# A change to a kernel

A Trainium2 kernel in raw Bass. Each change is traced through the code before it is run; then its result is given, and at the end why.

## The inputs

From the reference program:

~~~python
kernel_name = 'mk_adaln_ffn_d1_seqx_r8_67c5cd'
~~~

The reference program's inputs, by name, type and shape:

~~~text
x: float32 [64, 32, 512]
cond_512: float32 [64, 64]
L0_cond_weights: float32 [4, 32, 32, 3]
L0_cond_biases: float32 [4, 32]
L0_cond_mod_w: float32 [4, 32, 64]
L0_cond_mod_b: float32 [4, 32]
L0_ffn_lora_A: float32 [8, 16, 512]
L0_ffn_lora_B: float32 [8, 512, 16]
L0_ffn_W: float32 [512, 512]
L0_ffn_bias: float32 [512]
L0_ffn_lora_weights: float32 [8]
~~~

## The kernel

This version passes the check below. Parts that the changes do not touch are left out, as marked.

~~~python
from contextlib import ExitStack
import numpy as np
import concourse.bass as bass
from concourse import mybir
F32 = mybir.dt.float32
F32R = mybir.dt.float32r
ALU = mybir.AluOpType
ACT = mybir.ActivationFunctionType
B, C, L = 64, 32, 512
LAYERS, K, STYLE = 4, 3, 64
RANKS = 128
P = 128
POS = P // C
J = L // POS
OCT = 8
QUAD = 4
NOCT = B // OCT
HALVES = OCT // QUAD
TAPS = 6
SCALE = 1.0 / float(np.sqrt(C * K ** 2))
LORA_SCALE = 32 / 16
EPS = 1e-8
SPLIT = [(1, 0), (0, 1), (0, 0)]
BLUR = [1 / 8, 3 / 8, 3 / 8, 1 / 8]
W0T, W2T, W1F, W0F, W1T, W2F, W3F = range(7)
def build(nc, wpack, style, cols, lora_a, lora_b, wt, bias, x_blocks, x_edges, x_rows, out):
    ctx = ExitStack()
    with ctx:
        def sb(name, shape, dtype=F32):
            return ctx.enter_context(nc.sbuf_tensor(name, shape, dtype))
        def pair(name, shape):
            return [sb(f"{name}_hi", shape, F32R), sb(f"{name}_lo", shape, F32R)]
        def pb(name, shape):
            return ctx.enter_context(nc.psum_tensor(name, shape, F32))
        def sem(name):
            return ctx.enter_context(nc.semaphore(name))
        w_sb = sb("w_sb", [P, 7, K * C])
        style_sb = sb("style_sb", [STYLE, LAYERS * P + B])
        cols_sb = sb("cols_sb", [P, 9])
        lora_a_sb = sb("lora_a_sb", [P, J, POS])
# ... lines 41 to 48 left out
        blur3r = sb("blur3r", [P, TAPS * C])
        s0t = sb("s0t", [P, 8 * C])
# ... lines 51 to 55 left out
        s0f = sb("s0f", [P, 12 * C])
        s2f = sb("s2f", [P, 12 * C])
        s1f = sb("s1f", [P, 16 * C])
        s3f = sb("s3f", [P, 10 * C])
        w3_taps = sb("w3_taps", [P, 2, C])
        sty = sb("sty", [P, LAYERS, B])
        sty2 = sb("sty2", [P, LAYERS, B])
        root = sb("root", [P, LAYERS, B])
        root01 = sb("root01", [P, B])
        dem1 = sb("dem1", [P, B])
        dem2 = sb("dem2", [P, B])
        dem3 = sb("dem3", [P, B])
        eps_col = sb("eps_col", [P, 1])
        act_warm = sb("act_warm", [P, 1])
        wsq = sb("wsq", [C, LAYERS, K, POS, C])
        sc_t = sb("sc_t", [P, B])
        sc_v = sb("sc_v", [P, B])
        sc_y0 = sb("sc_y0", [P, B])
        bs_y0 = sb("bs_y0", [P, B])
        bs_v = sb("bs_v", [P, B])
        bs_t = sb("bs_t", [P, B])
        bs_end = sb("bs_end", [P, B])
        out_scale = sb("out_scale", [P, B // QUAD])
        out_const = sb("out_const", [P, B // QUAD])
# ... lines 80 to 82 left out
        full_y0 = sb("full_y0", [P, 2, OCT, C])
# ... lines 84 to 90 left out
        e_t = sb("e_t", [P, 8, B])
# ... lines 92 to 105 left out
        ones = sb("ones", [P, P])
        ps_y = [pb(f"ps_y{h}", [P, L]) for h in range(HALVES)]
        ps_z = [pb(f"ps_z{h}", [P, L]) for h in range(HALVES)]
        ps_av = pb("ps_av", [P, L])
        ps_ay0 = pb("ps_ay0", [P, L])
        ps_h = pb("ps_h", [P, L])
        ps_h4 = pb("ps_h4", [P, L])
        LORA_BANK = [ps_h, ps_h4, ps_y[1], ps_y[0]]
        e_dram = nc.dram_tensor("edge_rows", [2, 2 * POS, B, C], F32, kind="Internal").ap()
        ld_style = sem("ld_style")
        ld_cols = sem("ld_cols")
        ld_w = sem("ld_w")
        ld_xe = sem("ld_xe")
        ld_wt = sem("ld_wt")
# ... lines 120 to 129 left out
        strip_t = sem("strip_t")
        strip_s1t = sem("strip_s1t")
        split_high = sem("split_high")
        split_low = sem("split_low")
        strip_f = sem("strip_f")
# ... lines 135 to 137 left out
        demod_in = sem("demod_in")
        squared = sem("squared")
# ... lines 140 to 144 left out
        dem_mm = sem("dem_mm")
        rooted = sem("rooted")
        lora_mm = sem("lora_mm")
        lora_added = sem("lora_added")
# ... lines 149 to 155 left out
        edge_mm = sem("edge_mm")
        e_stage = sem("e_stage")
# ... lines 158 to 163 left out
        at_ready = sem("at_ready")
# ... lines 165 to 169 left out
        ay0_full = sem("ay0_full")
# ... lines 171 to 185 left out
        block = ctx.enter_context(nc.Block())
        def window(strip, first, n=POS):
            return strip[:, first * C:(first + n) * C]
        def over_c(t, n=C):
            return t.unsqueeze(2).broadcast_to([P, OCT, n])
        def every_other(t, q, k0):
            return t[q, :].rearrange("c (k o) -> c k o", o=C)[:, k0:min(k0 + 5, TAPS):2, :]
        def repeated(kind):
            return w_sb[0:C, kind, :].rearrange("c (k o) -> c k o", o=C).unsqueeze(2).broadcast_to([C, K, POS, C])
        @block.sync
        def _(sp):
            sp.dma_start(style_sb[:, :], style).then_inc(ld_style, 16)
            sp.dma_start(w_sb[:, :, :].rearrange("p k f -> p (k f)"), wpack).then_inc(ld_w, 16)
            sp.dma_start(x_edge[:, :, :], x_edges).then_inc(ld_xe, 16)
            sp.dma_start(w_eff[:, :, :].rearrange("p q o -> p (q o)"), wt).then_inc(ld_wt, 16)
            sp.wait_ge(zeroed, 1)
            for h in range(HALVES):
                sp.dma_start(x_half[h][:, :, 1:1 + J], x_blocks[:, h * QUAD:(h + 1) * QUAD, :]).then_inc(ld_x[h], 16)
            for h in range(HALVES):
                sp.dma_start(r_half[h][:, :], x_rows[h * P:(h + 1) * P, :]).then_inc(ld_r[h], 16)
            def shift_taps(n):
                sp.wait_ge(h_ready, n + 1)
                sp.dma_start(taps[C:P, :, 1, :, :], taps[0:P - C, :, 0, :, :]).then_inc(taps_in, 16)
                sp.dma_start(taps[0:3 * C, 1:3, 3, :, :], taps[C:P, 0:2, 0, :, :]).then_inc(taps_in, 16)
            shift_taps(0)
            sp.wait_ge(e_rows, 1)
            for side in range(2):
                sp.dma_start(e_dram[side].rearrange("k b c -> b k c"),
                             e_out[side * B:(side + 1) * B, :, :].bitcast(F32)
                             .rearrange("b a (q c) -> b (a q) c", q=POS)).then_inc(edge_written, 16)
            def octet(i, last):
                for h in range(HALVES):
                    sp.wait_ge(y_low[h], i + 1)
                    sp.dma_start(y_half[h][0:P:P - 1, :, :, :, :].bitcast(F32).rearrange("s a q b c -> s (a q) (b c)"),
                                 e_dram[:, :, bass.ds(i * OCT + h * QUAD, QUAD), :].rearrange("s k b c -> s k (b c)")
                                 ).then_inc(ends_in[h], 16)
                    if not last:
                        sp.wait_ge(conv_mm[h], i + 1)
                        sp.dma_start(x_half[h][:, :, 1:1 + J],
                                     x_blocks[:, bass.ds((i + 1) * OCT + h * QUAD, QUAD), :]).then_inc(ld_x[h], 16)
                if not last:
                    shift_taps(i + 1)
                for h in range(HALVES):
                    sp.wait_ge(o_ready[h], i + 1)
                    sp.dma_start(out[bass.ds((i * HALVES + h) * P, P), :], o_half[h][:, :]).then_inc(stored[h], 16)
                    if not last:
                        sp.dma_start(r_half[h][:, :],
                                     x_rows[bass.ds(((i + 1) * HALVES + h) * P, P), :]).then_inc(ld_r[h], 16)
            sp.wait_ge(edge_written, 32)
            with sp.Fori(0, NOCT - 1) as i:
                octet(i, False)
            octet(NOCT - 1, True)
            for h in range(HALVES):
                sp.wait_ge(stored[h], 16 * NOCT)
        @block.gpsimd
        def _(pool):
# ... lines 242 to 250 left out
            def low_strip(k):
                full, (high, low) = strips[k]
                pool.wait_ge(split_high, k + 1)
                nc.gpsimd.tensor_tensor(low[:, :], full[:, :], high[:, :].bitcast(F32),
                                        ALU.subtract).then_inc(split_low, 1)
                pool.wait_ge(split_low, k + 1)
            pool.wait_ge(zeroed, 1)
            pool.wait_ge(ld_w, 16)
            def place(strip, kind):
                for p in range(POS):
                    q = slice(p * C, (p + 1) * C)
                    nc.gpsimd.tensor_copy(strip[q, p * C:(p + K) * C], w_sb[q, kind, :]).then_inc(strip_t, 1)
            place(s2t, W2T)
            pool.wait_ge(strip_t, POS)
            pool.wait_ge(ld_xe, 16)
            pool.wait_ge(sty_ready, 1)
            nc.gpsimd.tensor_tensor(e_x[:, :, :], x_edge[:, :, :], sty[:, 0:1, :].broadcast_to([P, 4, B]),
                                    ALU.mult).then_inc(e_in, 1)
            pool.wait_ge(e_in, 1)
            place(s0t, W0T)
            pool.wait_ge(strip_t, 2 * POS)
            for k in range(2):
                nc.gpsimd.tensor_scalar(w1_blur[:, k, :], w_sb[:, W1F, :], 2.0 * BLUR[k], None,
                                        ALU.mult).then_inc(blur1_step, 1)
            pool.wait_ge(blur1_step, 2)
            for j in range(len(BLUR)):
# ... lines 277 to 291 left out
            for q in range(POS):
# ... lines 293 to 295 left out
                pool.wait_ge(w_low, q + 1)
            pool.wait_ge(lora_added, POS)
            for k in range(2):
                nc.gpsimd.tensor_tensor(w_part[:, k, :], w_eff[:, 2 * k, :], w_eff[:, 2 * k + 1, :],
# ... lines 300 to 304 left out
            def octet(i):
                for h in range(HALVES):
                    pool.wait_ge(ld_r[h], 16 * (i + 1))
                    nc.gpsimd.tensor_tensor(r_half[h][:, :], r_half[h][:, :], bias_sb[:, :],
                                            ALU.add).then_inc(r_biased[h], 1)
                    pool.wait_ge(r_biased[h], i + 1)
# ... lines 311 to 313 left out
        def _(act):
            act.dma_start(cols_sb[:, :], cols).then_inc(ld_cols, 16)
            act.dma_start(lora_b_sb[:, :], lora_b).then_inc(ld_lora_b, 16)
            act.dma_start(lora_a_sb[:, :, :].rearrange("r j q -> r (j q)"), lora_a).then_inc(ld_lora_a, 16)
            act.dma_start(bias_sb[:, :], bias.broadcast_to([P, L])).then_inc(ld_bias, 16)
            act.wait_ge(zeroed, 1)
            nc.scalar.activation(act_warm[:, :], eps_col[:, :], ACT.Sqrt)
            act.wait_ge(ld_cols, 16)
            nc.scalar.mul(coef[:, :], cols_sb[:, 8:9], LORA_SCALE).then_inc(coef_ready, 1)
            act.wait_ge(coef_ready, 1)
            act.wait_ge(ld_lora_b, 16)
            nc.scalar.activation(lora_bc[:, :], lora_b_sb[:, :], ACT.Copy, scale=coef[:, 0:1]).then_inc(lora_ready, 1)
            def place(strip, at, src, n):
                for p in range(POS):
                    q = slice(p * C, (p + 1) * C)
                    nc.scalar.activation(strip[q, at(p) * C:(at(p) + n) * C].rearrange("c (k o) -> c k o", o=C),
                                         src(p, q), ACT.Copy).then_inc(strip_f, 1)
            def shift_taps(n):
                act.wait_ge(h_ready, n + 1)
                for q, rows, src, blocks in ((2, slice(64, P), slice(0, 64), slice(0, 3)),
                                             (2, slice(0, 64), slice(64, P), slice(1, 3)),
                                             (3, slice(96, P), slice(0, 32), slice(0, 3)),
                                             (1, slice(0, 32), slice(96, P), slice(1, 3))):
                    before = slice(blocks.start - 1, blocks.stop - 1) if blocks.start else blocks
                    nc.scalar.activation(taps[rows, blocks, q, :, :].rearrange("p g b c -> p g (b c)"),
                                         taps[src, before, 0, :, :].rearrange("p g b c -> p g (b c)"),
                                         ACT.Copy).then_inc(taps_moved, 1)
            def high(full, parts, full_sem, high_sem, n):
                act.wait_ge(full_sem, n + 1)
                nc.scalar.activation(parts[0][:, :, :, :], full[:, :, :, :], ACT.Copy).then_inc(high_sem, 1)
            def high_w(q):
                act.wait_ge(lora_added, q + 1)
                nc.scalar.activation(w_pair[0][:, q, :], w_eff[:, q, :], ACT.Copy).then_inc(w_high, 1)
            act.wait_ge(ld_w, 16)
            place(s0f, lambda p: p + 3, lambda p, q: w_sb[q, W0F, :].rearrange("c (k o) -> c k o", o=C), K)
            act.wait_ge(dem_mm, 1)
            nc.scalar.activation(root[:, 2, :], ps_av[:, 2 * B:3 * B], ACT.Sqrt, bias=eps_col[:, :]).then_inc(rooted, 1)
            act.wait_ge(blur3_ready, 1)
            for p in range(POS):
                q = slice(p * C, (p + 1) * C)
                nc.scalar.activation(w3_taps[q, :, :],
                                     blur3r[q, :].rearrange("c (k o) -> c k o", o=C)[:, 3 - p:6 - p:2, :],
                                     ACT.Copy).then_inc(w3_ready, 1)
            for l, kind in ((3, W3F), (0, W0F), (1, W1T)):
                nc.scalar.activation(wsq[:, l, :, :, :], repeated(kind), ACT.Square).then_inc(squared, 1)
            act.wait_ge(dem_mm, 2)
            nc.scalar.activation(root[:, 0:2, :].rearrange("p l b -> p (l b)"), ps_z[1][:, 0:2 * B],
                                 ACT.Sqrt, bias=eps_col[:, :])
            nc.scalar.activation(root[:, 3, :], ps_z[1][:, 3 * B:4 * B], ACT.Sqrt,
                                 bias=eps_col[:, :]).then_inc(rooted, 1)
            act.wait_ge(blur1r_ready, 1)
            for p in range(POS):
                q = slice(p * C, (p + 1) * C)
                first = {0: -2, 1: -1, 2: -1, 3: 0}[p]
                nc.scalar.activation(s1t[q, (first + 4) * C:(first + 7) * C].rearrange("c (k o) -> c k o", o=C),
                                     every_other(blur1r, q, 4 - p + 2 * first), ACT.Copy).then_inc(strip_s1t, 1)
            act.wait_ge(blur1_step, 2 + len(BLUR))
            place(s1f, lambda p: 2 * p + 2, lambda p, q: blur1[q, :].rearrange("c (k o) -> c k o", o=C), TAPS)
            act.wait_ge(strip_t, POS)
            nc.scalar.activation(s2t_pair[0][:, :], s2t[:, :], ACT.Copy).then_inc(split_high, 1)
            place(s2f, lambda p: p + 3, lambda p, q: w_sb[q, W2F, :].rearrange("c (k o) -> c k o", o=C), K)
            act.wait_ge(strip_t, 2 * POS)
            nc.scalar.activation(s0t_pair[0][:, :], s0t[:, :], ACT.Copy).then_inc(split_high, 1)
            act.wait_ge(strip_s1t, POS)
            nc.scalar.activation(s1t_pair[0][:, :], s1t[:, :], ACT.Copy).then_inc(split_high, 1)
            place(s3f, lambda p: p // 2 + 3, lambda p, q: every_other(blur3r, q, 3 - p + 2 * (p // 2 - 1)), 3)
# ... lines 380 to 385 left out
            high(full_v, a_v, av_full, av_high, 1)
            def octet(i, walk=True, start=True):
                first = isinstance(i, int) and i == 0
                for h in range(HALVES):
                    if h == 0 and walk and not first:
                        high(full_v, a_v, av_full, av_high, i + 1)
                    act.wait_ge(conv_mm[h], i + 1)
                    if not first:
                        act.wait_ge(z_mm[h], i)
                    nc.scalar.activation(y_half[h][:, 0, :, :, :].rearrange("j q b c -> j b q c"),
                                         ps_y[h][:, :].rearrange("j (b q c) -> j b q c", b=QUAD, q=POS),
# ... lines 397 to 409 left out
        def _(dve):
            done = [0]
            def link(ins):
                done[0] += 1
                ins.then_inc(ve, 1)
                dve.wait_ge(ve, done[0])
            V = nc.vector
            dve.wait_ge(ld_w, 16)
            w2 = repeated(W2F)
            V.tensor_tensor(wsq[:, 2, :, :, :], w2, w2, ALU.mult).then_inc(demod_in, 1)
            dve.wait_ge(sty_mm, 1)
            dve.wait_ge(ld_cols, 16)
            for l in range(LAYERS):
                last = V.tensor_scalar(sty[:, l, :], ps_z[0][:, l * B:(l + 1) * B], cols_sb[:, l:l + 1], SCALE,
                                       ALU.add, ALU.mult)
            last.then_inc(sty_ready, 1)
            dve.wait_ge(sty_ready, 1)
            V.tensor_tensor(sty2[:, :, :], sty[:, :, :], sty[:, :, :], ALU.mult).then_inc(demod_in, 1)
            def blur(j, *kernels, signal=None):
                for dst, kind, gain in kernels:
                    part = dst[:, j * C:(j + K) * C]
                    last = V.scalar_tensor_tensor(part, w_sb[:, kind, :], gain * BLUR[j], part, ALU.mult, ALU.add)
                if signal is None:
                    link(last)
                else:
                    last.then_inc(signal, 1)
            dve.wait_ge(zeroed, 1)
            blur(0, (blur3r, W3F, 1.0))
            V.tensor_scalar(bs_end[:, :], sty[:, 2, :], cols_sb[:, 5:6], -2.0 * BLUR[0], ALU.mult, ALU.mult)
            blur(1, (blur3r, W3F, 1.0))
            V.tensor_scalar(bs_v[:, :], sty[:, 2, :], cols_sb[:, 5:6], 2.0, ALU.mult, ALU.mult)
            blur(2, (blur3r, W3F, 1.0))
            V.tensor_scalar(bs_t[:, :], sty[:, 3, :], cols_sb[:, 6:7], None, ALU.mult)
            blur(3, (blur3r, W3F, 1.0), signal=blur3_ready)
            V.tensor_tensor(sc_v[:, :], sty[:, 2, :], sty[:, 1, :], ALU.mult)
            dve.wait_ge(rooted, 1)
            link(V.reciprocal(dem2[:, :], root[:, 2, :]))
            link(V.tensor_tensor(sc_t[:, :], sty[:, 3, :], dem2[:, :], ALU.mult))
            def start_taps(col):
                for slot in range(2):
                    last = V.tensor_tensor(full_t[:, slot, :, :],
                                           w3_taps[:, slot, :].unsqueeze(1).broadcast_to([P, OCT, C]),
                                           over_c(sc_t[:, col]), ALU.mult)
                last.then_inc(at_full, 1)
            def low(full, parts, high_sem, ready, n):
                dve.wait_ge(high_sem, n)
                V.tensor_tensor(parts[1][:, :, :, :], full[:, :, :, :], parts[0][:, :, :, :].bitcast(F32),
                                ALU.subtract).then_inc(ready, 1)
            dve.wait_ge(w3_ready, POS)
            start_taps(slice(0, OCT))
            blur(0, (blur1r, W1T, 2.0))
            dve.wait_ge(rooted, 2)
            V.tensor_tensor(root01[:, :], root[:, 0, :], root[:, 1, :], ALU.mult)
            blur(1, (blur1r, W1T, 2.0))
            blur(2, (blur1r, W1T, 2.0))
            blur(3, (blur1r, W1T, 2.0), signal=blur1r_ready)
            def scale_av(col):
                V.tensor_tensor(full_v[:, :, :, :], ps_av[:, :].rearrange("p (s b c) -> p s b c", s=2, b=OCT),
                                sc_v[:, col].unsqueeze(1).unsqueeze(3).broadcast_to([P, 2, OCT, C]),
                                ALU.mult).then_inc(av_full, 1)
            def scale_ay0(col):
                V.tensor_tensor(full_y0[:, :, :, :], ps_ay0[:, :].rearrange("p (s b c) -> p s b c", s=2, b=OCT),
                                sc_y0[:, col].unsqueeze(1).unsqueeze(3).broadcast_to([P, 2, OCT, C]),
                                ALU.mult).then_inc(ay0_full, 1)
            def scale_h(col):
                V.tensor_tensor(taps[:, 0:2, 0, :, :], ps_h[:, :].rearrange("p (s b c) -> p s b c", s=2, b=OCT),
                                sty[:, 0, col].unsqueeze(1).unsqueeze(3).broadcast_to([P, 2, OCT, C]), ALU.mult)
                V.tensor_tensor(taps[0:C, 2, 0, :, :], ps_h4[0:C, 0:OCT * C].rearrange("p (b c) -> p b c", b=OCT),
                                sty[0:C, 0, col].unsqueeze(2).broadcast_to([C, OCT, C]),
                                ALU.mult).then_inc(h_ready, 1)
            def add_lora(q):
                dve.wait_ge(lora_mm, q + 1)
                dve.wait_ge(ld_wt, 16)
                V.tensor_tensor(w_eff[:, q, :], w_eff[:, q, :], LORA_BANK[q][:, :], ALU.add).then_inc(lora_added, 1)
            dve.wait_ge(av_mm, 1)
            scale_av(slice(0, OCT))
            V.reciprocal(dem1[:, :], root[:, 1, :])
            link(V.reciprocal(sc_y0[:, :], root01[:, :]))
            link(V.tensor_scalar(bs_y0[:, :], dem1[:, :], cols_sb[:, 4:5], None, ALU.mult))
            V.tensor_copy(e_y0[:, 0:7:3, :], bs_y0[:, :].unsqueeze(1).broadcast_to([P, 3, B]))
            dve.wait_ge(edge_mm, 1)
            two = [P, 2, B]
            y0_left, y0_right = e_y0[:, 2:6:3, :], e_y0[:, 1:5:3, :]
            for k, dst in ((0, y0_left), (1, y0_right)):
                last = V.tensor_tensor(dst, ps_y[0][:, 2 * k * B:2 * (k + 1) * B].rearrange("p (k b) -> p k b", b=B),
                                       sc_y0[:, :].unsqueeze(1).broadcast_to(two), ALU.mult)
            link(last)
            for dst in (y0_left, y0_right):
                last = V.tensor_tensor(dst, dst, bs_y0[:, :].unsqueeze(1).broadcast_to(two), ALU.add)
            last.then_inc(e_stage, 1)
            add_lora(0)
            dve.wait_ge(ay0_mm, 1)
            scale_ay0(slice(0, OCT))
            add_lora(1)
            add_lora(2)
            def end_stage(dst, src, scale, shift):
                eight = [P, 8, B]
                link(V.tensor_tensor(dst[:, :, :], src[:, :].rearrange("p (k b) -> p k b", b=B),
                                     scale[:, :].unsqueeze(1).broadcast_to(eight), ALU.mult))
                return V.tensor_tensor(dst[:, :, :], dst[:, :, :], shift[:, :].unsqueeze(1).broadcast_to(eight),
                                       ALU.add)
            dve.wait_ge(edge_mm, 2)
            link(end_stage(e_v, ps_z[0], sc_v, bs_v))
            V.tensor_tensor(e_v[0:C, 0, :], e_v[0:C, 0, :], bs_end[0:C, :], ALU.add)
            V.tensor_tensor(e_v[P - C:P, 7, :], e_v[P - C:P, 7, :], bs_end[P - C:P, :],
                            ALU.add).then_inc(e_stage, 1)
            dve.wait_ge(h_mm, 1)
            dve.wait_ge(taps_zeroed, 1)
            scale_h(slice(0, OCT))
            start_taps(slice(OCT, 2 * OCT))
            add_lora(3)
            dve.wait_ge(edge_mm, 3)
            end_stage(e_t, ps_z[1], sc_t, bs_t).then_inc(e_stage, 1)
            low(full_t, a_t, at_high, at_ready, 1)
            V.reciprocal(dem3[:, :], root[:, 3, :])
            dve.wait_ge(edge_mm, 4)
            link(V.tensor_copy(e_const[:, :], ps_z[0][:, B:2 * B]))
            V.tensor_tensor(e_diff[:, :, :], ps_z[0][:, 0:3 * B].rearrange("p (k b) -> p k b", b=B)[:, 0:3:2, :],
                            e_const[:, :].unsqueeze(1).broadcast_to(two), ALU.subtract).then_inc(e_stage, 1)
            link(V.tensor_tensor(const_rep[:, :], e_const[:, :], dem3[:, :], ALU.mult))
            dve.wait_ge(av_mm, 2)
            scale_av(slice(OCT, 2 * OCT))
            low(full_v, a_v, av_high, av_ready, 1)
            dve.wait_ge(turned_mm, 1)
            link(V.tensor_copy(e_out[:, 0, :], ps_z[1][:, 0:P]))
            V.tensor_tensor(e_out[:, 1, :], ps_z[1][:, 0:P], e_out[:, 0, :].bitcast(F32),
                            ALU.subtract).then_inc(e_rows, 1)
            for r in range(QUAD):
# ... lines 538 to 541 left out
            def copy_w_total():
                dve.wait_ge(wtot_mm, 1)
                V.tensor_copy(w_total[:, :], ps_z[0][:, :]).then_inc(wtot_copied, 1)
                dve.wait_ge(wtot_copied, 1)
            def octet(i, walk=True, start=True):
                def col(n):
                    return slice(n * OCT, (n + 1) * OCT) if isinstance(n, int) else bass.ds(n * OCT, OCT)
                def row(t, h):
                    return t[:, bass.ds(i * HALVES + h, 1)]
                def add_const(h):
                    dve.wait_ge(r_biased[h], i + 1)
                    V.scalar_tensor_tensor(r_half[h][:, :], w_total[:, :], row(out_const, h), r_half[h][:, :],
                                           ALU.mult, ALU.add).then_inc(r_const[h], 1)
                def y_low_part(h):
                    dve.wait_ge(y_high[h], i + 1)
                    V.tensor_tensor(y_half[h][:, 1, :, :, :].rearrange("j q b c -> j b q c"),
                                    ps_y[h][:, :].rearrange("j (b q c) -> j b q c", b=QUAD, q=POS),
                                    y_half[h][:, 0, :, :, :].bitcast(F32).rearrange("j q b c -> j b q c"),
                                    ALU.subtract).then_inc(y_low[h], 1)
# ... lines 561 to 580 left out
                for h in range(HALVES):
# ... lines 582 to 585 left out
                    V.scalar_tensor_tensor(o_half[h][:, :], ps_z[h][:, :], row(out_scale, h), r_half[h][:, :],
                                           ALU.mult, ALU.add).then_inc(o_ready[h], 1)
                    if start and h == 0:
                        low(full_t, a_t, at_high, at_ready, i + 2)
# ... lines 590 to 595 left out
        def _(pe):
            mm = nc.tensor.matmul
            def keep_warm(n):
                for _ in range(n):
                    mm(ps_ay0[:, :], warm[:, 0:P], warm[:, :], start=True, stop=True)
            pe.wait_ge(warm_ready, 1)
            keep_warm(5)
            pe.wait_ge(ld_style, 16)
            for l in range(LAYERS):
                last = mm(ps_z[0][:, l * B:(l + 1) * B], style_sb[:, l * P:(l + 1) * P],
                          style_sb[:, LAYERS * P:], start=True, stop=True)
            last.then_inc(sty_mm, 1)
            def lora(q):
                mm(LORA_BANK[q][:, :], lora_a_sb[:, :, q], lora_bc[:, :],
                   start=True, stop=True).then_inc(lora_mm, 1)
            keep_warm(7)
            pe.wait_ge(demod_in, 2)
            def sum_squares(dst, l):
                for k in range(K):
                    last = mm(dst[:, l * B:(l + 1) * B], wsq[:, l, k, :, :].rearrange("i r o -> i (r o)"),
                              sty2[0:C, l, :], start=(k == 0), stop=(k == K - 1))
                return last
            sum_squares(ps_av, 2).then_inc(dem_mm, 1)
            pe.wait_ge(lora_ready, 1)
            pe.wait_ge(ld_lora_a, 16)
            lora(0)
            def walk(dst, *terms):
                passes = [(strip[pw], first, state[pm], slot) for strip, first, state, slot in terms
                          for pw, pm in (SPLIT if len(strip) == 2 else [(0, 0)])]
                for k, (strip, first, state, slot) in enumerate(passes):
                    last = mm(dst, window(strip, first), state[:, slot, :, :].rearrange("p b c -> p (b c)"),
                              start=(k == 0), stop=(k == len(passes) - 1))
                return last
            one, two = slice(0, OCT * C), slice(OCT * C, 2 * OCT * C)
            def walk_t_to_v(s2t_pair=s2t_pair, a_t=a_t):
                walk(ps_av[:, one], (s2t_pair, 0, a_t, 1))
                walk(ps_av[:, two], (s2t_pair, 2, a_t, 0)).then_inc(av_mm, 1)
            def walk_v_to_y0(s1t_pair=s1t_pair, a_v=a_v):
                walk(ps_ay0[:, one], (s1t_pair, 2, a_v, 0), (s1t_pair, 0, a_v, 1))
                walk(ps_ay0[:, two], (s1t_pair, 6, a_v, 0), (s1t_pair, 4, a_v, 1)).then_inc(ay0_mm, 1)
            def walk_y0_to_x(s0t_pair=s0t_pair, a_y0=a_y0):
                walk(ps_h4[:, one], (s0t_pair, 4, a_y0, 1))
                walk(ps_h[:, one], (s0t_pair, 0, a_y0, 0))
                walk(ps_h[:, two], (s0t_pair, 4, a_y0, 0), (s0t_pair, 0, a_y0, 1)).then_inc(h_mm, 1)
            def accumulate(*terms):
                for k, (dst, w, m) in enumerate(terms):
                    last = mm(dst, w, m, start=(k == 0), stop=(k == len(terms) - 1))
                return last
            def blocks(t, first, n, step=1):
                return t[:, first:first + (n - 1) * step + 1:step, :]
            def banked(ps, first, n, step=1):
                return blocks(ps[:, :].rearrange("p (k b) -> p k b", b=B), first, n, step)
            pe.wait_ge(strip_t, POS)
            pe.wait_ge(at_full, 1)
            walk_t_to_v([s2t], [full_t])
            for n, l in enumerate((3, 0, 1)):
                pe.wait_ge(squared, n + 1)
                last = sum_squares(ps_z[1], l)
            last.then_inc(dem_mm, 1)
            pe.wait_ge(strip_f, POS)
            pe.wait_ge(e_in, 1)
            p0 = ps_y[0]
            accumulate((banked(p0, 0, 4), window(s0f, 4), blocks(e_x, 0, 4)),
                       (banked(p0, 0, 2, 2), window(s0f, 0), blocks(e_x, 1, 2, 2)),
                       (banked(p0, 1, 2, 2), window(s0f, 8), blocks(e_x, 0, 2, 2))).then_inc(edge_mm, 1)
            lora(1)
            pe.wait_ge(av_full, 1)
            pe.wait_ge(strip_s1t, POS)
            walk_v_to_y0([s1t], [full_v])
            pe.wait_ge(e_stage, 1)
            pe.wait_ge(strip_f, 2 * POS)
            p1 = ps_z[0]
            accumulate((banked(p1, 0, 4), window(s1f, 4), blocks(e_y0, 2, 4)),
                       (banked(p1, 1, 3), window(s1f, 12), blocks(e_y0, 0, 3)))
            accumulate((banked(p1, 4, 4), window(s1f, 8), blocks(e_y0, 1, 4)),
                       (banked(p1, 4, 3), window(s1f, 0), blocks(e_y0, 4, 3))).then_inc(edge_mm, 1)
            lora(2)
            pe.wait_ge(ay0_full, 1)
            pe.wait_ge(lora_added, 2)
            walk_y0_to_x([s0t], [full_y0])
            pe.wait_ge(e_stage, 2)
            pe.wait_ge(strip_f, 3 * POS)
            p2 = ps_z[1]
            accumulate((banked(p2, 0, 8), window(s2f, 4), blocks(e_v, 0, 8)),
                       (banked(p2, 0, 3), window(s2f, 0), blocks(e_v, 5, 3)),
                       (banked(p2, 5, 3), window(s2f, 8), blocks(e_v, 0, 3)),
                       (banked(p2, 4, 2), window(s2f, 0), blocks(e_v, 2, 2)),
                       (banked(p2, 2, 2), window(s2f, 8), blocks(e_v, 4, 2)),
                       (banked(p2, 6, 1), window(s2f, 0), blocks(e_v, 1, 1)),
                       (banked(p2, 1, 1), window(s2f, 8), blocks(e_v, 6, 1)),
                       ).then_inc(edge_mm, 1)
            lora(3)
            pe.wait_ge(e_stage, 3)
            pe.wait_ge(strip_f, 4 * POS)
            accumulate(
                       (banked(p1, 0, 3), window(s3f, 4), blocks(e_t, 0, 3)),
                       (banked(p1, 0, 3), window(s3f, 2), blocks(e_t, 5, 3)),
                       (banked(p1, 0, 1), window(s3f, 0), blocks(e_t, 3, 1)),
                       (banked(p1, 1, 1), window(s3f, 0), blocks(e_t, 1, 1)),
                       (banked(p1, 2, 1), window(s3f, 6), blocks(e_t, 4, 1)),
                       (banked(p1, 1, 1), window(s3f, 6), blocks(e_t, 6, 1)),
                       ).then_inc(edge_mm, 1)
            pe.wait_ge(split_low, 3)
            pe.wait_ge(at_ready, 1)
            walk_t_to_v()
            def turn_ends():
                pe.wait_ge(e_stage, 4)
                pe.wait_ge(ident_ready, 1)
                nc.tensor.transpose(ps_z[1][:, 0:P], e_diff[:, :, :].rearrange("p s b -> p (s b)"),
                                    ident[:, :]).then_inc(turned_mm, 1)
            def sum_w():
                pe.wait_ge(wfold_ready, 1)
                mm(ps_z[0][:, :], ones[:, :], w_fold[:, :], start=True, stop=True).then_inc(wtot_mm, 1)
            def convolve(h):
                for b in range(QUAD):
                    s = h * QUAD + b
                    for g in range(3):
                        last = mm(ps_y[h][:, b * P:(b + 1) * P], x_half[h][:, b, g:g + J],
                                  taps[:, g, :, s, :], start=(g == 0), stop=(g == 2))
                last.then_inc(conv_mm[h], 1)
            def feed_forward(h):
                for q in range(POS):
                    for k, (py, pw) in enumerate(SPLIT):
                        last = mm(ps_z[h][:, :], y_half[h][:, py, q, :, :].rearrange("j b c -> j (b c)"),
                                  w_pair[pw][:, q, :], start=(q == 0 and k == 0), stop=(q == POS - 1 and k == 2))
                last.then_inc(z_mm[h], 1)
            def octet(i, last_octet):
                first_octet = isinstance(i, int) and i == 0
                if not last_octet and not first_octet:
                    pe.wait_ge(at_ready, i + 1)
                    walk_t_to_v()
                pe.wait_ge(ld_x[0], 16 * (i + 1))
                pe.wait_ge(taps_in, 32 * (i + 1))
                pe.wait_ge(taps_moved, 4 * (i + 1))
                if first_octet:
                    pe.wait_ge(lora_added, POS)
                convolve(0)
                if first_octet:
                    turn_ends()
                if not last_octet:
                    pe.wait_ge(av_ready, i + 1)
                    walk_v_to_y0()
                pe.wait_ge(ld_x[1], 16 * (i + 1))
                convolve(1)
                if first_octet:
                    sum_w()
                if not last_octet:
                    pe.wait_ge(ay0_ready, i + 1)
                    walk_y0_to_x()
                for h in range(HALVES):
                    pe.wait_ge(ends_in[h], 16 * (i + 1))
# ... lines 747 to 753 left out
            with pe.Fori(1, NOCT - 1) as i:
                octet(i, False)
            octet(NOCT - 1, True)
_OUT = (B, C, L)
def kernel(**inputs):
    import concourse.bacc as bacc
    from concourse.bass_utils import run_bass_kernel_spmd
    a = {k: np.asarray(v) for k, v in inputs.items()}
    w = a["L0_cond_weights"]
    rev = w[:, :, :, ::-1]
    kinds = [w[0].transpose(0, 2, 1), w[2].transpose(0, 2, 1), w[1].transpose(0, 2, 1),
             rev[0].transpose(1, 2, 0), rev[1].transpose(1, 2, 0), rev[2].transpose(1, 2, 0),
             rev[3].transpose(1, 2, 0)]
    wpack = np.tile(np.stack(kinds, 1).reshape(C, 7 * K * C), (POS, 1))
    mod = a["L0_cond_mod_w"].transpose(2, 0, 1)
    mod = np.broadcast_to(mod[:, :, None, :], (STYLE, LAYERS, POS, C)).reshape(STYLE, LAYERS * P)
    style = np.concatenate([mod, a["cond_512"].T], 1)
    lw = np.broadcast_to(a["L0_ffn_lora_weights"][:, None], (8, 16)).reshape(P, 1)
    cols = np.concatenate([np.tile(a["L0_cond_mod_b"].T, (POS, 1)), np.tile(a["L0_cond_biases"].T, (POS, 1)), lw], 1)
    x = a["x"]
    blocks = x.reshape(B, C, J, POS).transpose(3, 1, 0, 2).reshape(P, B, J)
    arrays = {
        "wpack": wpack, "style": style, "cols": cols,
# ... lines 777 to 786 left out
    args = [nc.dram_tensor(k, v.shape, F32, kind="ExternalInput").ap() for k, v in arrays.items()]
    res = nc.dram_tensor("out", (B * C, L), F32, kind="ExternalOutput").ap()
# ... lines 789 to 792 left out
~~~

## The check

Each version is built for the chip and then run in the instruction-level simulator with its race detector on. The run must end, and the outputs must be finite and agree with the reference within bounds. A version can fail by a data race, a semaphore race, a deadlock, NaN or inf, wrong values, a read of memory that it has not written, or a refusal by the build. The simulator fills memory that was never written with NaN and refuses most reads of bytes that still belong to an earlier tile. The race detector takes semaphore waits and drains, with what follows from them, as order. Queue order serves between TensorE's matmuls and transposes, except in the row-tile case below; on another engine it does not order a compute instruction's write after an earlier compute instruction's read, whatever the distance. It also counts as data races, when nothing orders them, two engines on one PSUM bank and 32-partition quadrant, reads included; two matmuls from different row tiles of one tiling mode into one bank and quadrant; and two Pool instructions in which different Q7 cores both read or both write the same 16 partitions, the cores being counted from each operand's start partition. A wait on an engine's compute instruction covers its earlier compute instructions. Most reads of SBUF or PSUM bytes last written under another tensor's name are refused, padding included.

## Change 1, to the kernel above

~~~diff
--- before.py
+++ after.py
@@ -22,7 +22,7 @@
 EPS = 1e-8
 SPLIT = [(1, 0), (0, 1), (0, 0)]
 BLUR = [1 / 8, 3 / 8, 3 / 8, 1 / 8]
-W0T, W2T, W1F, W0F, W1T, W2F, W3F = range(7)
+W0T, W2T, W1F, W0F, W1T, W3F, W2F = range(7)
 def build(nc, wpack, style, cols, lora_a, lora_b, wt, bias, x_blocks, x_edges, x_rows, out):
     ctx = ExitStack()
     with ctx:
@@ -67,7 +67,7 @@
         dem3 = sb("dem3", [P, B])
         eps_col = sb("eps_col", [P, 1])
         act_warm = sb("act_warm", [P, 1])
-        wsq = sb("wsq", [C, LAYERS, K, POS, C])
+        wsq = sb("wsq", [K * C, LAYERS, POS, C])
         sc_t = sb("sc_t", [P, B])
         sc_v = sb("sc_v", [P, B])
         sc_y0 = sb("sc_y0", [P, B])
@@ -110,7 +110,7 @@
         ps_ay0 = pb("ps_ay0", [P, L])
         ps_h = pb("ps_h", [P, L])
         ps_h4 = pb("ps_h4", [P, L])
-        LORA_BANK = [ps_h, ps_h4, ps_y[1], ps_y[0]]
+        LORA_BANK = [ps_h, ps_y[1], ps_ay0, ps_av]
         e_dram = nc.dram_tensor("edge_rows", [2, 2 * POS, B, C], F32, kind="Internal").ap()
         ld_style = sem("ld_style")
         ld_cols = sem("ld_cols")
@@ -190,8 +190,10 @@
             return t.unsqueeze(2).broadcast_to([P, OCT, n])
         def every_other(t, q, k0):
             return t[q, :].rearrange("c (k o) -> c k o", o=C)[:, k0:min(k0 + 5, TAPS):2, :]
-        def repeated(kind):
-            return w_sb[0:C, kind, :].rearrange("c (k o) -> c k o", o=C).unsqueeze(2).broadcast_to([C, K, POS, C])
+        SQUARED = W0F, W1T, W3F, W2F
+        def tap_weights(k, first, n):
+            return (w_sb[k * C:(k + 1) * C, SQUARED[first]:SQUARED[first] + n, k * C:(k + 1) * C]
+                    .unsqueeze(2).broadcast_to([C, n, POS, C]))
         @block.sync
         def _(sp):
             sp.dma_start(style_sb[:, :], style).then_inc(ld_style, 16)
@@ -344,18 +346,22 @@
             def high_w(q):
                 act.wait_ge(lora_added, q + 1)
                 nc.scalar.activation(w_pair[0][:, q, :], w_eff[:, q, :], ACT.Copy).then_inc(w_high, 1)
-            act.wait_ge(ld_w, 16)
-            place(s0f, lambda p: p + 3, lambda p, q: w_sb[q, W0F, :].rearrange("c (k o) -> c k o", o=C), K)
+            def square(k):
+                nc.scalar.activation(wsq[k * C:(k + 1) * C, 0:3, :, :], tap_weights(k, 0, 3),
+                                     ACT.Square).then_inc(squared, 1)
             act.wait_ge(dem_mm, 1)
             nc.scalar.activation(root[:, 2, :], ps_av[:, 2 * B:3 * B], ACT.Sqrt, bias=eps_col[:, :]).then_inc(rooted, 1)
+            act.wait_ge(ld_w, 16)
+            square(0)
             act.wait_ge(blur3_ready, 1)
             for p in range(POS):
                 q = slice(p * C, (p + 1) * C)
                 nc.scalar.activation(w3_taps[q, :, :],
                                      blur3r[q, :].rearrange("c (k o) -> c k o", o=C)[:, 3 - p:6 - p:2, :],
                                      ACT.Copy).then_inc(w3_ready, 1)
-            for l, kind in ((3, W3F), (0, W0F), (1, W1T)):
-                nc.scalar.activation(wsq[:, l, :, :, :], repeated(kind), ACT.Square).then_inc(squared, 1)
+            square(1)
+            square(2)
+            place(s0f, lambda p: p + 3, lambda p, q: w_sb[q, W0F, :].rearrange("c (k o) -> c k o", o=C), K)
             act.wait_ge(dem_mm, 2)
             nc.scalar.activation(root[:, 0:2, :].rearrange("p l b -> p (l b)"), ps_z[1][:, 0:2 * B],
                                  ACT.Sqrt, bias=eps_col[:, :])
@@ -415,8 +421,10 @@
                 dve.wait_ge(ve, done[0])
             V = nc.vector
             dve.wait_ge(ld_w, 16)
-            w2 = repeated(W2F)
-            V.tensor_tensor(wsq[:, 2, :, :, :], w2, w2, ALU.mult).then_inc(demod_in, 1)
+            for k in range(K):
+                w2 = tap_weights(k, 3, 1)
+                last = V.tensor_tensor(wsq[k * C:(k + 1) * C, 3:4, :, :], w2, w2, ALU.mult)
+            last.then_inc(demod_in, 1)
             dve.wait_ge(sty_mm, 1)
             dve.wait_ge(ld_cols, 16)
             for l in range(LAYERS):
@@ -434,14 +442,9 @@
                 else:
                     last.then_inc(signal, 1)
             dve.wait_ge(zeroed, 1)
-            blur(0, (blur3r, W3F, 1.0))
-            V.tensor_scalar(bs_end[:, :], sty[:, 2, :], cols_sb[:, 5:6], -2.0 * BLUR[0], ALU.mult, ALU.mult)
-            blur(1, (blur3r, W3F, 1.0))
-            V.tensor_scalar(bs_v[:, :], sty[:, 2, :], cols_sb[:, 5:6], 2.0, ALU.mult, ALU.mult)
-            blur(2, (blur3r, W3F, 1.0))
-            V.tensor_scalar(bs_t[:, :], sty[:, 3, :], cols_sb[:, 6:7], None, ALU.mult)
+            for j in range(len(BLUR) - 1):
+                blur(j, (blur3r, W3F, 1.0))
             blur(3, (blur3r, W3F, 1.0), signal=blur3_ready)
-            V.tensor_tensor(sc_v[:, :], sty[:, 2, :], sty[:, 1, :], ALU.mult)
             dve.wait_ge(rooted, 1)
             link(V.reciprocal(dem2[:, :], root[:, 2, :]))
             link(V.tensor_tensor(sc_t[:, :], sty[:, 3, :], dem2[:, :], ALU.mult))
@@ -458,11 +461,13 @@
             dve.wait_ge(w3_ready, POS)
             start_taps(slice(0, OCT))
             blur(0, (blur1r, W1T, 2.0))
-            dve.wait_ge(rooted, 2)
-            V.tensor_tensor(root01[:, :], root[:, 0, :], root[:, 1, :], ALU.mult)
+            V.tensor_tensor(sc_v[:, :], sty[:, 2, :], sty[:, 1, :], ALU.mult)
             blur(1, (blur1r, W1T, 2.0))
+            V.tensor_scalar(bs_t[:, :], sty[:, 3, :], cols_sb[:, 6:7], None, ALU.mult)
             blur(2, (blur1r, W1T, 2.0))
+            V.tensor_scalar(bs_v[:, :], sty[:, 2, :], cols_sb[:, 5:6], 2.0, ALU.mult, ALU.mult)
             blur(3, (blur1r, W1T, 2.0), signal=blur1r_ready)
+            V.tensor_scalar(bs_end[:, :], sty[:, 2, :], cols_sb[:, 5:6], -2.0 * BLUR[0], ALU.mult, ALU.mult)
             def scale_av(col):
                 V.tensor_tensor(full_v[:, :, :, :], ps_av[:, :].rearrange("p (s b c) -> p s b c", s=2, b=OCT),
                                 sc_v[:, col].unsqueeze(1).unsqueeze(3).broadcast_to([P, 2, OCT, C]),
@@ -483,6 +488,8 @@
                 V.tensor_tensor(w_eff[:, q, :], w_eff[:, q, :], LORA_BANK[q][:, :], ALU.add).then_inc(lora_added, 1)
             dve.wait_ge(av_mm, 1)
             scale_av(slice(0, OCT))
+            dve.wait_ge(rooted, 2)
+            link(V.tensor_tensor(root01[:, :], root[:, 0, :], root[:, 1, :], ALU.mult))
             V.reciprocal(dem1[:, :], root[:, 1, :])
             link(V.reciprocal(sc_y0[:, :], root01[:, :]))
             link(V.tensor_scalar(bs_y0[:, :], dem1[:, :], cols_sb[:, 4:5], None, ALU.mult))
@@ -517,10 +524,10 @@
             dve.wait_ge(taps_zeroed, 1)
             scale_h(slice(0, OCT))
             start_taps(slice(OCT, 2 * OCT))
-            add_lora(3)
             dve.wait_ge(edge_mm, 3)
             end_stage(e_t, ps_z[1], sc_t, bs_t).then_inc(e_stage, 1)
             low(full_t, a_t, at_high, at_ready, 1)
+            add_lora(3)
             V.reciprocal(dem3[:, :], root[:, 3, :])
             dve.wait_ge(edge_mm, 4)
             link(V.tensor_copy(e_const[:, :], ps_z[0][:, B:2 * B]))
@@ -608,14 +615,12 @@
             def lora(q):
                 mm(LORA_BANK[q][:, :], lora_a_sb[:, :, q], lora_bc[:, :],
                    start=True, stop=True).then_inc(lora_mm, 1)
-            keep_warm(7)
+            keep_warm(3)
             pe.wait_ge(demod_in, 2)
-            def sum_squares(dst, l):
-                for k in range(K):
-                    last = mm(dst[:, l * B:(l + 1) * B], wsq[:, l, k, :, :].rearrange("i r o -> i (r o)"),
-                              sty2[0:C, l, :], start=(k == 0), stop=(k == K - 1))
-                return last
-            sum_squares(ps_av, 2).then_inc(dem_mm, 1)
+            def sum_squares(dst, l, at):
+                return mm(dst[:, l * B:(l + 1) * B], wsq[:, at, :, :].rearrange("i r o -> i (r o)"),
+                          sty2[0:K * C, l, :], start=True, stop=True)
+            sum_squares(ps_av, 2, 3).then_inc(dem_mm, 1)
             pe.wait_ge(lora_ready, 1)
             pe.wait_ge(ld_lora_a, 16)
             lora(0)
@@ -648,9 +653,9 @@
             pe.wait_ge(strip_t, POS)
             pe.wait_ge(at_full, 1)
             walk_t_to_v([s2t], [full_t])
-            for n, l in enumerate((3, 0, 1)):
-                pe.wait_ge(squared, n + 1)
-                last = sum_squares(ps_z[1], l)
+            pe.wait_ge(squared, K)
+            for at, l in enumerate((0, 1, 3)):
+                last = sum_squares(ps_z[1], l, at)
             last.then_inc(dem_mm, 1)
             pe.wait_ge(strip_f, POS)
             pe.wait_ge(e_in, 1)
@@ -658,10 +663,14 @@
             accumulate((banked(p0, 0, 4), window(s0f, 4), blocks(e_x, 0, 4)),
                        (banked(p0, 0, 2, 2), window(s0f, 0), blocks(e_x, 1, 2, 2)),
                        (banked(p0, 1, 2, 2), window(s0f, 8), blocks(e_x, 0, 2, 2))).then_inc(edge_mm, 1)
-            lora(1)
             pe.wait_ge(av_full, 1)
             pe.wait_ge(strip_s1t, POS)
             walk_v_to_y0([s1t], [full_v])
+            lora(1)
+            pe.wait_ge(ay0_full, 1)
+            pe.wait_ge(lora_added, 1)
+            pe.wait_ge(strip_t, 2 * POS)
+            walk_y0_to_x([s0t], [full_y0])
             pe.wait_ge(e_stage, 1)
             pe.wait_ge(strip_f, 2 * POS)
             p1 = ps_z[0]
@@ -670,9 +679,7 @@
             accumulate((banked(p1, 4, 4), window(s1f, 8), blocks(e_y0, 1, 4)),
                        (banked(p1, 4, 3), window(s1f, 0), blocks(e_y0, 4, 3))).then_inc(edge_mm, 1)
             lora(2)
-            pe.wait_ge(ay0_full, 1)
-            pe.wait_ge(lora_added, 2)
-            walk_y0_to_x([s0t], [full_y0])
+            lora(3)
             pe.wait_ge(e_stage, 2)
             pe.wait_ge(strip_f, 3 * POS)
             p2 = ps_z[1]
@@ -684,20 +691,17 @@
                        (banked(p2, 6, 1), window(s2f, 0), blocks(e_v, 1, 1)),
                        (banked(p2, 1, 1), window(s2f, 8), blocks(e_v, 6, 1)),
                        ).then_inc(edge_mm, 1)
-            lora(3)
-            pe.wait_ge(e_stage, 3)
-            pe.wait_ge(strip_f, 4 * POS)
-            accumulate(
-                       (banked(p1, 0, 3), window(s3f, 4), blocks(e_t, 0, 3)),
-                       (banked(p1, 0, 3), window(s3f, 2), blocks(e_t, 5, 3)),
-                       (banked(p1, 0, 1), window(s3f, 0), blocks(e_t, 3, 1)),
-                       (banked(p1, 1, 1), window(s3f, 0), blocks(e_t, 1, 1)),
-                       (banked(p1, 2, 1), window(s3f, 6), blocks(e_t, 4, 1)),
-                       (banked(p1, 1, 1), window(s3f, 6), blocks(e_t, 6, 1)),
-                       ).then_inc(edge_mm, 1)
-            pe.wait_ge(split_low, 3)
-            pe.wait_ge(at_ready, 1)
-            walk_t_to_v()
+            def end_stage_3():
+                pe.wait_ge(e_stage, 3)
+                pe.wait_ge(strip_f, 4 * POS)
+                accumulate(
+                           (banked(p1, 0, 3), window(s3f, 4), blocks(e_t, 0, 3)),
+                           (banked(p1, 0, 3), window(s3f, 2), blocks(e_t, 5, 3)),
+                           (banked(p1, 0, 1), window(s3f, 0), blocks(e_t, 3, 1)),
+                           (banked(p1, 1, 1), window(s3f, 0), blocks(e_t, 1, 1)),
+                           (banked(p1, 2, 1), window(s3f, 6), blocks(e_t, 4, 1)),
+                           (banked(p1, 1, 1), window(s3f, 6), blocks(e_t, 6, 1)),
+                           ).then_inc(edge_mm, 1)
             def turn_ends():
                 pe.wait_ge(e_stage, 4)
                 pe.wait_ge(ident_ready, 1)
@@ -727,10 +731,13 @@
                 pe.wait_ge(ld_x[0], 16 * (i + 1))
                 pe.wait_ge(taps_in, 32 * (i + 1))
                 pe.wait_ge(taps_moved, 4 * (i + 1))
-                if first_octet:
-                    pe.wait_ge(lora_added, POS)
                 convolve(0)
                 if first_octet:
+                    end_stage_3()
+                    pe.wait_ge(split_low, 3)
+                    pe.wait_ge(at_ready, 1)
+                    pe.wait_ge(lora_added, POS)
+                    walk_t_to_v()
                     turn_ends()
                 if not last_octet:
                     pe.wait_ge(av_ready, i + 1)
@@ -762,8 +769,8 @@
     w = a["L0_cond_weights"]
     rev = w[:, :, :, ::-1]
     kinds = [w[0].transpose(0, 2, 1), w[2].transpose(0, 2, 1), w[1].transpose(0, 2, 1),
-             rev[0].transpose(1, 2, 0), rev[1].transpose(1, 2, 0), rev[2].transpose(1, 2, 0),
-             rev[3].transpose(1, 2, 0)]
+             rev[0].transpose(1, 2, 0), rev[1].transpose(1, 2, 0), rev[3].transpose(1, 2, 0),
+             rev[2].transpose(1, 2, 0)]
     wpack = np.tile(np.stack(kinds, 1).reshape(C, 7 * K * C), (POS, 1))
     mod = a["L0_cond_mod_w"].transpose(2, 0, 1)
     mod = np.broadcast_to(mod[:, :, None, :], (STYLE, LAYERS, POS, C)).reshape(STYLE, LAYERS * P)
~~~

### Trace

1. The diff, hunk by hunk.
 - Kind indices: W3F becomes 5 and W2F becomes 6. The host `kinds` list swaps its last two entries.
 - `wsq` becomes [96, 4, 4, 32].
 - `LORA_BANK` becomes ps_h, ps_y[1], ps_ay0, ps_av.
 - `repeated` is replaced by `SQUARED` and `tap_weights`.
 - ACT: `square(k)` is new, s0f placement moves after the squares, and the `ld_w` wait moves.
 - DVE: three squares into slot 3; `bs_*` and `sc_v` move among the blur1r steps; the `rooted` 2 wait and root01 move after `scale_av`; `add_lora(3)` moves after `low(full_t)`.
 - PE: `keep_warm(3)`, one-matmul `sum_squares`, `squared` wait of K. `lora(1)`, `lora(3)` and the first `walk_y0_to_x` move. Edge stage 3 and the first full `walk_t_to_v` move behind `convolve(0)`, as does the `lora_added` POS wait.

2. Do the weight slices name the right data? `SQUARED` = (3, 4, 5, 6). `tap_weights(k, 0, 3)` takes kinds 3..5 (W0F, W1T, W3F) and `tap_weights(k, 3, 1)` takes kind 6 (W2F). The host puts rev[3] at 5 and rev[2] at 6, which agrees. `wpack` is tiled POS times over partitions, so partitions 32k..32k+31 hold all 32 input rows, and columns 32k..32k+31 are tap k. Slots are therefore layers 0, 1, 3, 2. PE pairs (at, l) as (0,0), (1,1), (2,3) and (3,2), which matches.

3. Is one 96-row matmul the old sum? The old form added three matmuls over `sty2[0:C]`. The new one contracts over partitions 0..95 with `sty2[0:96, l, :]`. The `mod` broadcast, `mod_b` tile and weights repeat the style per 32-partition group, so row 32k+i carries style i. The sums are equal apart from rounding. Each write is `start=True, stop=True` on disjoint columns of 64. The PSUM page of the Trainium skill says `first_mm` clears bits and not data, so finished neighbouring columns survive.

4. Operand legality and coverage. DVE squares for k = 0, 1, 2 use [32, 1, 4, 32] at partitions 0, 32, 64, both inputs in one quadrant. ACT squares use [32, 3, 4, 32]. Together they write all 96 partitions and slots 0..3. `demod_in` rises once on the third DVE square, which covers the earlier ones, and once for sty2, so the wait of 2 is right. ACT raises `squared` to 3, matched by `pe.wait_ge(squared, K)`.

5. ACT order. `dem_mm` 1 needs only `demod_in` 2, which does not need ACT beyond `cols`. `square(0)` follows the `ld_w` wait. `place(s0f)` comes after `zeroed` and `ld_w`, and gives `strip_f` 4 before `dem_mm` 2 is waited on. PE raises `dem_mm` 2 before it waits for `strip_f` POS. There is no cycle here.

6. Does any moved DVE value lack an order? `sc_v` is written before linked blur(1), so `scale_av` sees it. `bs_t` precedes linked blur(2). `bs_v` and `bs_end` precede later links such as root01's, well before `end_stage`. root01 follows `rooted` 2 and is linked before its reciprocal. dem1 is unlinked, but the next link on sc_y0 covers it before bs_y0 reads. blur1r no longer depends on `rooted` 2, and ACT waits for `dem_mm` 2 before `blur1r_ready`; neither side waits on the other in a ring.

7. ps_h with `lora(0)`: `add_lora(0)` reads it and PE waits `lora_added` 1 before `walk_y0_to_x`. ps_h4 has no LoRA use now, so the wait of 1 rather than 2 is sufficient. The walk needs s0t, and `strip_t` 2*POS = 8 is waited on; full_y0 is closed by `ay0_full` 1.

8. ps_y[1] with `lora(1)`: `add_lora(1)` reads it, and the next writer is `convolve(1)`, behind `lora_added` 4. ps_ay0 with `lora(2)`: its earlier reader `scale_ay0` is closed by the `ay0_full` 1 wait already passed; the next writer, `walk_v_to_y0` in octet 0, is behind `lora_added` 4. ps_av with `lora(3)`: `av_full` 1 closes `scale_av`'s read; ACT's root read was closed through `rooted` 1, DVE and `at_full` 1. The next writer `walk_t_to_v` follows `lora_added` 4.

9. Is `convolve(0)` safe without the LoRA wait? It writes ps_y[0]. Its earlier reader is DVE's e_y0 scaling, closed by `e_stage` 1. No LoRA result lies in that bank now. Taps are covered by `taps_in` 32, whose DMAs waited for `h_ready`, and by `taps_moved` 4.

10. ps_z[0] and ps_z[1]. Stage 1 results in ps_z[0] are read before `e_stage` 2; stage 3 overwrites them after `e_stage` 3. Stage 2 in ps_z[1] follows `e_stage` 2, which DVE issues after `rooted` 2, so ACT's root reads are done. `turn_ends` writes ps_z[1] after `e_stage` 4, and `sum_w` writes ps_z[0] after the same wait. Those banks stay ordered.

11. Counting through the prologue for a deadlock. DVE: `e_stage` 1, `add_lora(0)`, `ay0_full` 1, then `lora_mm` 2. PE issues `lora(1)` before waiting `ay0_full`. DVE then needs `lora_mm` 3, and PE gives it after `e_stage` 1 and `strip_f` 8. `edge_mm` 2 precedes `lora(2)`; `h_mm` 1 is earlier still. DVE gives `e_stage` 2; PE gives `edge_mm` 3; DVE gives `e_stage` 3, then needs `at_high` 1.
 After `convolve(0)`, PE raises `edge_mm` 4, then waits `at_ready` 1 and `lora_added` 4; DVE reaches both before waiting `edge_mm` 4. Then `walk_t_to_v` gives `av_mm` 2, and DVE's `e_stage` 4 comes before it waits for `av_mm` 2. `turned_mm` follows. That ring is open.

12. One dependency turned round: `add_lora(3)` now follows `low(full_t, ...)`, which waits for ACT's `at_high` 1. If ACT did `high_w(3)` before `high(full_t)`, the two would block each other. Those ACT lines (380 to 385) are left out, so the order cannot be settled. The printed lines show no cycle.

13. Overwrites of full tiles: the second `start_taps` follows `av_mm` 1, the second `scale_av` follows `ay0_mm` 1, and later full_y0 writes follow `h_mm` 1. `split_low` 3 is still waited before the split strips are used.

14. Forecast. No printed line shows a fault in values, banks or counts. The riskiest new access is `lora(2)` and `lora(3)` reusing ps_ay0 and ps_av; the waits on `ay0_full` 1, `av_full` 1 and `lora_added` POS close it. The remaining doubt is a deadlock through the left-out ACT order. A pass is expected.

Verdict before the run: it passes the check (chance of passing: 80 in 100).

### Result

The version passed the check.

## Why change 1 passed

A near version failed with a data race:

~~~text
RaceCondition: Single-core race (core 0)
READ(s0t) without proper synchronization with prior op WRITE(s0t) which is Pool instruction #28, but this READ is only synchronized with Pool instructions through #25.
Prior Instruction I-192 :  PL TensorCopy out=[dt.float32@s0t_set+16448:[[256, 32], [1, 96]]] in=[dt.float32@w_sb_set+43008:[[672, 32], [1, 96]]]  update:S[strip_t]++1
Current Instruction I-702 :  PE Matmult wait:S[lora_added]>=2 out=[dt.float32@ps_h4_set:[[512, 128], [1, 256]]] in=[dt.float32@full_y0_set+256:[[512, 128], [1, 256]], dt.float32@s0t_set+128:[[256, 128], [1, 128]]] start_tensor_calc=True stop_tensor_calc=True tile_size=(128, 128) tile_position=(0, 0) 
~~~

From that version to this one:

~~~diff
--- before.py
+++ after.py
@@ -111,5 +111,5 @@
         ps_h = pb("ps_h", [P, L])
         ps_h4 = pb("ps_h4", [P, L])
-        LORA_BANK = [ps_h, ps_h4, ps_y[1], ps_y[0]]
+        LORA_BANK = [ps_h, ps_y[1], ps_ay0, ps_av]
         e_dram = nc.dram_tensor("edge_rows", [2, 2 * POS, B, C], F32, kind="Internal").ap()
         ld_style = sem("ld_style")
@@ -669,5 +669,6 @@
             lora(1)
             pe.wait_ge(ay0_full, 1)
-            pe.wait_ge(lora_added, 2)
+            pe.wait_ge(lora_added, 1)
+            pe.wait_ge(strip_t, 2 * POS)
             walk_y0_to_x([s0t], [full_y0])
             pe.wait_ge(e_stage, 1)
@@ -731,6 +732,4 @@
                 pe.wait_ge(taps_in, 32 * (i + 1))
                 pe.wait_ge(taps_moved, 4 * (i + 1))
-                if first_octet:
-                    pe.wait_ge(lora_added, POS)
                 convolve(0)
                 if first_octet:
@@ -738,4 +737,5 @@
                     pe.wait_ge(split_low, 3)
                     pe.wait_ge(at_ready, 1)
+                    pe.wait_ge(lora_added, POS)
                     walk_t_to_v()
                     turn_ends()
~~~

The place most easily broken is the first `walk_y0_to_x([s0t], [full_y0])`. Pool writes s0t through `place(s0t, W0T)`, one `strip_t` increment per copy, four copies after the four of s2t.

Before the change this walk came after `pe.wait_ge(strip_f, 2 * POS)`. ACT's s1f copies, which bring `strip_f` to 8, follow `act.wait_ge(blur1_step, 2 + len(BLUR))`, and Pool issues the blur1 steps after `pool.wait_ge(strip_t, 2 * POS)`. So s0t was covered indirectly. The change moves the walk ahead of the `strip_f` wait and adds `pe.wait_ge(strip_t, 2 * POS)`, a wait for 8.

The near version has the early walk without that wait. Its message names I-702, a PE matmul reading s0t and waiting only on `lora_added`>=2, against Pool instruction #28 writing s0t, with order only through #25. The offset 16448 = 64·256 + 64 is the copy for p = 2. Instruction #25 is likely the e_x product, which `pe.wait_ge(e_in, 1)` covers; s0t copies follow it.

The deciding rule comes from the message and the check: a cross-engine read needs a semaphore path to the write. `lora_added` 1 suffices because ps_h4 no longer holds a LoRA result. The LoRA results in ps_ay0 and ps_av are held by `lora_added` POS before `walk_t_to_v()`.

On a chip. No chip run of this version is shown, and a pass in the simulator leaves that open.

The trace in hindsight. The deciding step is step 7: it names `strip_t` 2*POS = 8 as the cover for s0t and shows why `lora_added` 1 is enough. It does not say that the old order came through `strip_f` and `blur1_step`. Steps 8 and 9 close the new LoRA banks and the early `convolve(0)`.



Step 12 met left-out ACT lines and left a possible cycle between `high_w(3)` and `at_high` open; the pass settles that this cycle does not occur in the simulated program. Step 13's claim on later `full_y0` writes holds from the printed `dve.wait_ge(h_mm, 1)`, although the later scaling call is left out.

To carry over. When a consumer moves ahead of other waits on its queue, trace each operand's writer through the waits it used to follow, indirect chains included, and check that a wait still reaches the last write of each.
